# A change to a kernel

A Trainium2 kernel in raw Bass. Each change is traced through the code before it is run; then its result is given, and at the end why.

## The inputs

From the reference program:

~~~python
kernel_name = 'mk_gnn_resnorm_d4_gnn_r8_f0e264'
~~~

The reference program's inputs, by name, type and shape:

~~~text
x: float32 [1024, 512]
src: int32 [17408]
dst: int32 [17408]
edge_attr_32: float32 [17408, 32]
edge_attr_4: float32 [17408, 4]
edge_weight: float32 [17408]
L0_gnn_W_gcn: float32 [2, 512, 512]
L0_gnn_b_gcn: float32 [2, 512]
L0_gnn_W_mlp: float32 [2, 512, 512]
L0_gnn_b_mlp: float32 [2, 512]
L1_gnn_Ws: float32 [8, 512, 64]
L1_gnn_Wb: float32 [8, 64]
L1_gnn_a_w: float32 [8, 128]
L1_gnn_a_b: float32 [8]
L2_gnn_W_pre0: float32 [128, 128]
L2_gnn_b_pre0: float32 [128]
L2_gnn_W_pre1: float32 [128, 128]
L2_gnn_W_nd0: float32 [128, 128]
L2_gnn_b_nd0: float32 [128]
L2_gnn_W_nd1: float32 [128, 128]
L2_gnn_W_g1: float32 [256, 256]
L2_gnn_b_g1: float32 [256]
L2_gnn_W_g2: float32 [256, 256]
L2_gnn_b_g2: float32 [256]
L2_gnn_W_f1: float32 [32, 32]
L2_gnn_W_f2: float32 [32, 512]
L2_gnn_W_s1: float32 [384, 32]
L2_gnn_W_s2: float32 [32, 512]
L2_gnn_W_o0: float32 [128, 128]
L2_gnn_b_o0: float32 [128]
L2_gnn_W_o1: float32 [128, 128]
L3_gnn_wc: float32 [512, 512]
L3_gnn_wn: float32 [512, 512]
L3_gnn_bias: float32 [512]
~~~

## The kernel

This version passes the check below. Parts that the changes do not touch are left out, as marked.

~~~python
from contextlib import ExitStack
import concourse.bass as bass
from concourse import mybir
F32 = mybir.dt.float32
BF16 = mybir.dt.bfloat16
I32 = mybir.dt.int32
I16 = mybir.dt.int16
ALU = mybir.AluOpType
ACT = mybir.ActivationFunctionType
AX = mybir.AxisListType.X
P = 128
N = 1024
NB = N // P
D = 512
FB = D // P
E = 17408
TE = E // P
SUP = 256
TPS = SUP // P
S = E // SUP + NB - 1
T = S * TPS
# ... lines 22 to 25 left out
WIN = 4
REC = 39
R_SH, R_W, R_I, R_J = 32, 36, 37, 38
LAYERS = 2
HEADS, DH = 8, 64
MUL = 128
BIG = 1e30
# ... lines 33 to 35 left out
def sbuf(c, name, shape, dtype=F32, stack=None):
    return (stack or c.stack).enter_context(c.nc.sbuf_tensor(name, shape, dtype))
def psum(c, name, shape, stack, dtype=F32):
    return stack.enter_context(c.nc.psum_tensor(name, shape, dtype))
def semaphore(c, name):
    got = c.semaphores.enter_context(c.nc.semaphore(name))
    c.used.append(got)
    return got
# ... lines 44 to 52 left out
    count, before, mark, size = [0], [0], [0], [0]
    def chain(instruction):
        instruction.then_inc(finished, 1)
        count[0] += 1
        engine.wait_ge(finished, before[0] + count[0])
    def turn(i, per):
        before[0], mark[0], size[0] = i * per, count[0], per
    def close(turns):
        assert count[0] - mark[0] == size[0], (count[0] - mark[0], size[0])
        before[0], count[0] = 0, mark[0] + turns * size[0]
# ... lines 63 to 68 left out
    c.ident = sbuf(c, "ident", [P, P])
    c.before = sbuf(c, "before", [P, P])
    c.ones = sbuf(c, "ones", [P, P])
# ... lines 72 to 94 left out
def counts(c, j, i, n=1):
    return c.pair[:, j * NB + i:j * NB + i + n, 1, :]
def order_edges(c):
    nc = c.nc
    loaded, loaded_attr, step, attrs_in, attr32_in, filled, dummy_made = (semaphore(c, n) for n in (
        "edges_loaded", "attributes_loaded", "order_step", "attributes_copied", "attributes_32_loaded",
        "records_filled", "empty_record_made"))
    sums_ready, hot_ready, hot_w_ready, hot_used, perm_ready, weights_there = (semaphore(c, n) for n in (
# ... lines 103 to 106 left out
        semaphore(c, n) for n in ("totals_ready", "zero_made", "ratio_ready", "edges_placed", "matrices_cleared",
                                  "tiles_past", "keys_of_tiles", "low_digits_hot"))
    HR = 3
    with ExitStack() as stack:
        sb = lambda name, shape, dtype=F32: sbuf(c, name, shape, dtype, stack)
# ... lines 112 to 320 left out
    c.i_local = sbuf(c, "i_local", [P, T])
    c.pair = sbuf(c, "pair", [P, KEYS + WIN - 1, 2, P])
    c.numbers = sbuf(c, "numbers", [P, NB])
# ... lines 324 to 327 left out
    c.rows = c.nc.dram_tensor("records", [T * P, REC], F32, kind="Internal").ap()
    c.scattered = c.stack.enter_context(c.nc.semaphore("records_scattered"))
def build_adjacency(c):
# ... lines 331 to 333 left out
    RING = 3
    BY_VECTOR = 3
    step, hot_j_ready, hot_i_ready, weighted, built, added, decoded, wide, bias_ready, packed = (
        semaphore(c, n) for n in (
            "adjacency_step", "targets_hot", "sources_hot", "sources_weighted", "block_built", "block_added",
            "codes_split", "biases_wide", "bias_ready", "offsets_packed"))
    with ExitStack() as stack:
        sb = lambda name, shape, dtype=F32: sbuf(c, name, shape, dtype, stack)
# ... lines 342 to 355 left out
        with nc.Block() as block:
# ... lines 357 to 432 left out
            def _(pe):
# ... lines 434 to 440 left out
                for w in range(WINDOWS):
# ... lines 442 to 444 left out
                    to = built_ps[w % RING]
# ... lines 446 to 463 left out
def layer_norm(c, name, stack):
# ... lines 465 to 468 left out
    measured, variance_ready, root_ready = (
        semaphore(c, f"{what}_{name}") for what in ("blocks_measured", "variance_ready", "roots_ready"))
# ... lines 471 to 475 left out
    def scale(dve, chain, y, out):
# ... lines 477 to 490 left out
    stack = c.early_stack
# ... lines 492 to 502 left out
def load_gat_inputs(c, sp):
# ... lines 504 to 506 left out
    sp.dma_start(c.a_w, c.ins["L1_gnn_a_w"].partition_broadcast(P)).then_inc(c.gat_in, 16)
    sp.dma_start(c.a_b, c.ins["L1_gnn_a_b"].partition_broadcast(P)).then_inc(c.gat_in, 16)
def gcn_inputs(c):
    stack = c.gcn_stack
# ... lines 511 to 513 left out
    c.bias = sbuf(c, "bias_gcn", [P, LAYERS, D], F32, stack)
# ... lines 515 to 518 left out
    c.first_in = stack.enter_context(c.nc.semaphore("first_weights_loaded"))
    c.gcn_in = stack.enter_context(c.nc.semaphore("gcn_inputs_loaded"))
def load_gcn_weights(c, sp, l, loaded):
    sp.dma_start(c.w_gcn[:, l, :, :], c.ins["L0_gnn_W_gcn"][l].rearrange("(f p) o -> p f o", p=P)) \
        .then_inc(loaded, 16)
    sp.dma_start(c.w_mlp[:, l, :, :], c.ins["L0_gnn_W_mlp"][l].rearrange("(f p) o -> p f o", p=P)) \
        .then_inc(loaded, 16)
def load_gcn_inputs(c, sp):
    for l in range(LAYERS):
# ... lines 528 to 531 left out
        sp.dma_start(c.b_mlp[:, l, :], c.ins["L0_gnn_b_mlp"][l].partition_broadcast(P)).then_inc(c.gcn_in, 16)
    sp.dma_start(c.x[:], c.ins["x"].rearrange("(b p) d -> p b d", p=P)).then_inc(c.gcn_in, 16)
# ... lines 534 to 539 left out
def gcn(c):
    nc = c.nc
    layers = LAYERS
    deg_ready, safe_ready, root_ready, scaled, agg_ready, agg_out, out_ready, step, out_free = (
        semaphore(c, n) for n in ("degree_ready", "degree_safe", "degree_root", "gcn_scaled", "gcn_sums_ready",
                                  "gcn_sums_out", "gcn_out_ready", "gcn_step", "gcn_out_free"))
# ... lines 546 to 551 stand in the diff
        hs = sb("hs", [P, NB, D])
        degree = sb("degree", [P, NB])
        there = sb("there", [P, NB])
        root_p = sb("root_p", [P, NB])
        junk = sb("junk_gcn", [P, 2, P])
        agg = sb("agg", [P, FB, N])
        in_block = sb("in_block", [P, NB, TE])
# ... lines 559 to 569 left out
        measure, root, scale, measured = layer_norm(c, "gcn", stack)
        ps = [psum(c, f"gcn_ps{b}", [P, D], stack) for b in range(4)]
        deg_b = psum(c, "deg_b", [P, N], stack)
        out_ps = [psum(c, f"gcn_out_ps{b}", [P, D], stack) for b in range(2)]
        def find_places(dve, known):
            dve.wait_ge(sums_ready, 1)
# ... lines 576 to 592 left out
            nc.vector.tensor_copy(c.place_i[:], place[:]).then_inc(places_known, 1)
            known(nc.vector.tensor_scalar(c.block_of_sup[:], c.iota_sup[:], sup_end[:, 0:1], None, ALU.is_ge))
            for b in range(1, NB - 1):
# ... lines 596 to 601 stand in the diff
            for n in (1, 0):
                known(nc.vector.tensor_tensor(
                    each, c.w_s, c.a_w[:, :, n * DH:n * DH + DH].unsqueeze(1).to_broadcast([P, FB, HEADS, DH]),
# ... lines 605 to 611 left out
        with nc.Block() as block:
            @block.tensor
            def _(pe):
# ... lines 615 to 622 left out
                nc.tensor.matmul(ps[3][:, NB:2 * NB], c.ones[:], totals[:], start=True, stop=True) \
                    .then_inc(sums_ready, 1)
                for l in range(layers):
# ... lines 626 to 639 left out
                    for b in range(NB):
                        pe.wait_ge(agg_out, n + (FB if b < NB // 2 else 2 * FB))
                        if b >= 2 or l:
                            pe.wait_ge(out_free, l * NB + b - 1)
                        for k in range(FB):
# ... lines 645 to 650 stand in the diff
                nc.scalar.activation(root_p[:], root_p[:], ACT.Sqrt).then_inc(root_ready, 1)
                for l in range(layers):
                    for half in range(2):
                        for f in range(FB):
                            u = half * FB + f
                            if l and u == 0:
# ... lines 657 to 662 stand in the diff
                load_gat_inputs(c, sp)
                sp.wait_ge(c.gat_in, c.gat_inputs_in)
            @block.gpsimd
# ... lines 666 to 669 left out
            def _(dve):
# ... lines 671 to 691 left out
                nc.vector.reciprocal(root_p[:], root_p[:]).then_inc(safe_ready, 1)
                dve.wait_ge(root_ready, 1)
                chain(nc.vector.tensor_tensor(root_p[:], root_p[:], there[:], ALU.mult))
                for b in range(NB):
                    nc.vector.tensor_scalar(hs[:, b, :], c.x[:, b, :], root_p[:, b:b + 1], None, ALU.mult) \
# ... lines 697 to 702 stand in the diff
                        nc.vector.scalar_tensor_tensor(h[:, b % 4, :], out_ps[b % 2][:], root_p[:, b:b + 1],
                                                       c.bias[:, l, :], ALU.mult, ALU.add) \
                            .then_inc(out_free, 1)
# ... lines 706 to 715 left out
def gat(c):
# ... lines 717 to 720 left out
    (turned, turned_out, wx_ready, wx_out, set_up, atleast_made, mask_made, logs_ready, lnready, rows_ready, rows_taken,
     s_stored, step, sloped, topped, probs_ready, probs_turned, probs_out, sums_ready, heads_out, cols_ready, t_ready,
     leaked, records_back) = (semaphore(c, "gat_" + n) for n in (
# ... lines 724 to 726 left out
    turned_by = probs_out, semaphore(c, "gat_probs_out_dve")
# ... lines 728 to 730 left out
    s_arrived = [semaphore(c, f"gat_s_arrived_{h}") for h in range(HEADS)]
    s_rows = c.nc.dram_tensor("s_rows", [HEADS, N], F32, kind="Internal").ap()
    with ExitStack() as outer:
# ... lines 734 to 739 left out
        measure, root, scale, measured = layer_norm(c, "gat", outer)
        with ExitStack() as stack, nc.Block() as block:
            sb = lambda name, shape, dtype=F32: sbuf(c, name, shape, dtype, stack)
            AHEAD = 3
            x_t = sb("x_t", [P, FB, N])
            atleast = sb("atleast", [P, AHEAD, NB, P])
            s_row = sb("s_row", [HEADS, N])
            ps = [psum(c, f"gat_ps{b}", [P, 4, P], stack) for b in range(4)]
# ... lines 748 to 828 left out
        with ExitStack() as stack, nc.Block() as block:
# ... lines 830 to 847 left out
            def _(act):
                def slope(n):
# ... lines 850 to 854 left out
                    nc.scalar.activation(z[:, n % ZS, :], s_all[:, h, :], ACT.Identity, bias=t_low[:, h, b:b + 1],
                                         scale=0.2).then_inc(sloped, 1)
                def exponential(n):
# ... lines 858 to 860 left out
                    nc.scalar.activation(prob[:, n % ES, :], z[:, n % ZS, :], ACT.Exp, bias=top[:, n:n + 1],
                                         scale=-1.0).then_inc(probs_ready, 1)
# ... lines 863 to 903 left out
            def _(dve):
                chain, _, _ = chained(dve, step)
                def highest(n):
# ... lines 907 to 914 left out
                    nc.vector.tensor_tensor_reduce(out=zed, in0=log_num(b), in1=zed,
                                                   scale=-1.0, scalar=0.1 * BIG, op0=ALU.add, op1=ALU.min,
                                                   accum_out=top[:, n:n + 1]).then_inc(topped, 1)
                def take_turned(n):
                    dve.wait_ge(probs_turned, n + 1)
                    if n >= PS:
                        dve.wait_ge(sums_ready, n - PS + 1)
                    nc.vector.tensor_copy(prob_t[:, n % PS, :, :], turn_ps[n % 2][:]) \
                        .then_inc(turned_by[n % HEADS in ON_DVE], 1)
                def take_heads(b):
                    got = sum_ps[b % 2][:, :, 0:4 * (DH + 1)].rearrange("p k (j d) -> p k j d", d=DH + 1)
                    d = den[:, b % 2, :].rearrange("p (k j) -> p k j", j=4)
                    dve.wait_ge(sums_ready, (b + 1) * HEADS)
# ... lines 928 to 945 left out
HID = 32
Q_AT, P1_AT, X_AT = 0, HID, HID + 3 * MUL
# ... lines 948 to 951 left out
UNROLL = 6
# ... lines 953 to 956 left out
                stage(u - lag)
def interaction(c):
    nc = c.nc
# ... lines 960 to 987 stand in the diff
        near_rows = sb("near_rows", [P, NB, X_AT])
        rest = sb("near_rest", [P, 2, X_AT])
        w_pre = sb("w_pre", [P, 2, MUL])
# ... lines 991 to 1043 stand in the diff
            chain, _, _ = chained(pool, rest_step)
            for b in range(NB):
                pool.wait_ge(first_part, b + 1)
                r = rest[:, b % 2, :]
                chain(nc.gpsimd.tensor_tensor(r, near_rows[:, b, :], c.near[:, b, 0, :], ALU.subtract))
                chain(nc.gpsimd.tensor_copy(c.near[:, b, 1, :], r))
# ... lines 1050 to 1060 stand in the diff
                to = ps[b % 4][:].rearrange("p (f n) -> p f n", f=4)
                nc.tensor.transpose(to[:, 0, :], c.x[:, b, 0:MUL], c.ident[:])
                vectors = c.x[:, b, MUL:D].rearrange("p (u m) -> p m u", m=3)
# ... lines 1064 to 1091 stand in the diff
                nc.tensor.matmul(to[:, Q_AT:Q_AT + HID], p0_t[:, cut], c.w_s1[:, 0, :], start=True, stop=False)
                nc.tensor.matmul(to[:, Q_AT:Q_AT + HID], p0_t[:, cut], c.w_s1[:, 1, :], start=False, stop=True)
                for m in range(3):
# ... lines 1095 to 1157 stand in the diff
            nc.vector.scalar_tensor_tensor(
# ... lines 1159 to 1203 stand in the diff
    BY_DVE = tuple(tuple(m for m in range(3) if m not in taken) for taken in BY_ACT)
    SLOTS = 8
    ADDED, RAW = 4, 7
    def freed(engine, signal, u, ring, per=1):
        if u >= ring:
            engine.wait_ge(signal, (u - ring + 1) * per)
    with ExitStack() as stack, nc.Block() as block:
        sb = lambda name, shape, dtype=F32: sbuf(c, name, shape, dtype, stack)
        far_node = sb("far_node", [P, T], I32)
        half = sb("half", [P, 1])
# ... lines 1214 to 1273 left out
        def _(pe):
# ... lines 1275 to 1284 left out
            def turn(u):
# ... lines 1286 to 1293 left out
                last.then_inc(turned, 1)
            def hidden(u):
                pe.wait_ge(turned_out, u * 2 + 2)
                pe.wait_ge(q_ready, u + 1)
                nc.tensor.matmul(hid_ps[0:TPS * HID, :], c.w_f1[:], attr_t, start=True, stop=True)
                to = [hid_ps[(TPS + k) * HID:(TPS + k + 1) * HID, :] for k in range(TPS)]
# ... lines 1300 to 1305 left out
                last.then_inc(hid_ready, 1)
            def filters(u):
                pe.wait_ge(soft_shifted, u + 1)
                freed(pe, weights_ready, u, 1)
                for n, to in ((0, f_ps[:, 0, :]), (1, f_ps[:, 1, :]), (2, s_ps[:, 0, :]), (3, s_ps[:, 1, :])):
                    rows = slice(n * HID, n * HID + HID)
# ... lines 1312 to 1323 left out
            def add_second(u):
                of, n = msg[u % 2], 1 + len(BY_ACT[1])
                nc.tensor.matmul(sum_ps[:, 0:n * MUL], hot[:, u % 2, 1, :], of[:, 1, ADDED:ADDED + n, :], start=False,
                                 stop=False)
                nc.tensor.matmul(sum_ps[:], hot[:, u % 2, 1, :], of[:, 1, 0:FB, :], start=False, stop=True) \
                    .then_inc(sums_ready, 1)
# ... lines 1330 to 1336 stand in the diff
                freed(act, hid_ready, u, 1)
                nc.scalar.mul(inner_t, inner_ps.rearrange("p (k e) -> p k e", k=TPS), 1.0 / 3.0).then_inc(turned_out, 1)
                nc.scalar.copy(attr_t, attr_ps).then_inc(turned_out, 1)
            def take_hidden(u):
                act.wait_ge(hid_ready, u + 1)
                freed(act, filtered, u, 1)
                to = soft[:]
                nc.scalar.activation(to, hid_ps, ACT.Abs).then_inc(soft_step, 1)
                act.wait_ge(soft_step, u * 3 + 1)
                nc.scalar.activation(to, to, ACT.Exp, scale=-1.0).then_inc(soft_step, 1)
                act.wait_ge(soft_step, u * 3 + 2)
                nc.scalar.activation(to, to, ACT.Ln, scale=0.5, bias=half[:, 0:1]).then_inc(soft_step, 1)
            def take_filter(u):
# ... lines 1350 to 1354 left out
                to = weight[:, b, :, :, :].rearrange("p k (a o) v -> p k o a v", a=2)
                for k in range(TPS):
                    t = u * TPS + k
                    nc.scalar.activation(to[:, k, 0, :, :], got[:, k, 0, :, :], ACT.Copy,
                                         scale=c.recs[:, t, R_SH:R_SH + 1]).then_inc(filter_out, 1)
                    nc.scalar.copy(to[:, k, 1, :, :], got[:, k, 1, :, :]).then_inc(filter_out, 1)
            def scale_vectors(u):
                act.wait_ge(ip_ready, u * 2 + 2)
                r = u % UNROLL
                for k in range(TPS):
                    for m in range(3):
                        at = R_SH + 1 + m
                        last = nc.scalar.activation(
                            far[:, r, k, m * MUL:(m + 1) * MUL], far[:, r, k, (4 + m) * MUL:(5 + m) * MUL], ACT.Copy,
                            scale=c.recs[:, u * TPS + k, at:at + 1])
                last.then_inc(dots_ready, 1)
            def scale_firsts(u):
                act.wait_ge(firsts_ready, u + 1)
                for k in range(TPS):
                    for m in BY_ACT[k]:
                        at = R_SH + 1 + m
                        last = nc.scalar.activation(msg[u % 2][:, k, ADDED + 1 + m, :], msg[u % 2][:, k, RAW, :],
                                                    ACT.Copy, scale=c.recs[:, u * TPS + k, at:at + 1])
                last.then_inc(vectors_ready, 1)
            staged([(4, take_filter), (3, take_turned), (5, scale_firsts), (3, take_hidden), (4, scale_vectors)])
# ... lines 1380 to 1388 stand in the diff
                freed(dve, hid_ready, u, 3)
                nc.vector.tensor_scalar(hot_t[:, u % 3, :], places[:, u % 3, :], c.iota_col[:, 0:1], None,
                                        ALU.is_equal).then_inc(hot_t_ready, 1)
            def one_hot(u):
                freed(dve, sums_ready, u, 2)
# ... lines 1394 to 1398 left out
            def product(u):
                dve.wait_ge(near_ready, u + 1)
                for k in range(TPS):
                    dve.wait_ge(arrived[(u * TPS + k) % (UNROLL * TPS)], u // UNROLL * 16 + 16)
                to = far[:, u % UNROLL, :, 0:3 * MUL]
                nc.vector.tensor_tensor(to, near_ps[:, :, 0:3 * MUL], to, ALU.mult).then_inc(prod_ready, 1)
# ... lines 1405 to 1420 left out
            def messages(u):
# ... lines 1422 to 1431 left out
                nc.vector.tensor_tensor(scaled(0), scaled(0), scaled(1), ALU.add).then_inc(step, 1)
                dve.wait_ge(step, u * 2 + 1)
                nc.vector.tensor_tensor(scaled(0), scaled(0), scaled(2), ALU.add).then_inc(step, 1)
# ... lines 1435 to 1442 left out
                dve.wait_ge(step, u * 2 + 2)
                nc.vector.tensor_tensor(of[:, :, 0, :], scaled(0), weight[:, u % 2, :, 3, :], ALU.mult) \
                    .then_inc(msgs_ready, 1)
            def take_sums(u):
                block = block_of(u)
                dve.wait_ge(sums_ready, u + 1)
                freed(dve, sums_added, u, 1)
                to = c.sums[:, bass.ds(block, 1), :, :]
                nc.vector.tensor_tensor(to, to, sum_ps[:].rearrange("p (o f v) -> p o f v", o=1, f=FB), ALU.add) \
                    .then_inc(sums_added, 1)
            staged([(4, shift), (2, product), (7, take_sums), (5, messages), (6, block_of), (5, one_hot),
# ... lines 1454 to 1461 stand in the diff
        measure, root, scale, measured = layer_norm(c, "interaction", stack)
        ps = [psum(c, f"inter_ps{b}", [P, D], stack) for b in range(4)]
        ps_out = [psum(c, f"inter_out_ps{b}", [P, D], stack) for b in range(4)]
# ... lines 1465 to 1474 stand in the diff
                chain(nc.vector.tensor_tensor(scalars[:, b % 2, :], got[:, 0:MUL], c.b_o[:], ALU.add))
                vectors = c.x[:, b, MUL:D].rearrange("p (u m) -> p m u", m=3)
                nc.vector.scalar_tensor_tensor(vectors, vectors, 2.0, got[:, MUL:D].rearrange("p (m u) -> p m u", m=3),
                                               ALU.mult, ALU.add)
                chain(nc.vector.scalar_tensor_tensor(c.x[:, b, 0:MUL], c.x[:, b, 0:MUL], 2.0, scalars[:, b % 2, :],
# ... lines 1480 to 1483 left out
        def _(act):
            for b in range(NB):
                act.wait_ge(turned, b + 1)
                nc.scalar.copy(sums_t[:, :, b * P:b * P + P], ps[b % 4][:].rearrange("p (f n) -> p f n", f=4)) \
                    .then_inc(turned_out, 1)
            root(act)
# ... lines 1490 to 1496 stand in the diff
                    last = nc.tensor.transpose(ps[b % 4][:, f * P:f * P + P], c.sums[:, b, f, :],
                                               c.ident[:])
                last.then_inc(turned, 1)
            for b in range(NB):
                pe.wait_ge(turned_out, b + 1)
# ... lines 1502 to 1506 left out
                last.then_inc(out_ready, 1)
def graph_conv(c):
    nc = c.nc
    (loaded, scaled, turned, turned_out, agg_ready, agg_out, biased, out_ready, out_taken, measured, settled, padded,
     rooted, normed, stored) = (semaphore(c, "conv_" + n) for n in (
         "loaded", "rows_scaled", "turned", "turned_out", "sums_ready", "sums_out", "biased", "out_ready", "out_taken",
         "measured", "moments_ready", "variance_ready", "root_ready", "normed", "stored"))
    inverted = semaphore(c, "conv_inverted")
    with ExitStack() as stack, nc.Block() as block:
        sb = lambda name, shape, dtype=F32: sbuf(c, name, shape, dtype, stack)
        w_c = sb("w_c", [P, FB, D])
        w_n = sb("w_n", [P, FB, D])
        bias = sb("bias", [P, D])
        counted = sb("counted_rows", [P, 4, D])
        x_t = sb("x_t_conv", [P, FB, N])
# ... lines 1522 to 1531 left out
        def _(sp):
            for to, name in ((w_c, "L3_gnn_wc"), (w_n, "L3_gnn_wn")):
                sp.dma_start(to[:], c.ins[name].rearrange("(f p) o -> p f o", p=P)).then_inc(loaded, 16)
# ... lines 1535 to 1540 left out
        def _(pe):
# ... lines 1542 to 1562 left out
            for b in range(NB):
                cut = slice(b * P, b * P + P)
# ... lines 1565 to 1620 left out
        c.nc, c.stack, c.semaphores, c.used = nc, stack, ExitStack(), []
        c.ins, c.out = ins, out
# ... lines 1623 to 1660 left out
~~~

## The check

Each version is built for the chip and then run in the instruction-level simulator with its race detector on. The run must end, and the outputs must be finite and agree with the reference within bounds. A version can fail by a data race, a semaphore race, a deadlock, NaN or inf, wrong values, a read of memory that it has not written, or a refusal by the build. The simulator fills memory that was never written with NaN and refuses most reads of bytes that still belong to an earlier tile.

## Change 1, to the kernel above

~~~diff
--- before.py
+++ after.py
@@ -546,6 +546,8 @@
     degrees_turned = semaphore(c, "degrees_turned")
     again, totals_ready, sums_ready, counts_out, supers_known, places_known = (semaphore(c, n) for n in (
         "records_step", "record_totals", "record_prefix", "record_counts_out", "supers_known", "places_known"))
+    numbers_summed, numbers_ready, numbers_out = (semaphore(c, n) for n in (
+        "numbers_summed", "numbers_ready", "numbers_out"))
     with ExitStack() as stack:
         sb = lambda name, shape, dtype=F32: sbuf(c, name, shape, dtype, stack)
         h = sb("h", [P, 4, D])
@@ -596,6 +598,13 @@
                 known(nc.vector.tensor_scalar(sup_ge[:], c.iota_sup[:], sup_end[:, b:b + 1], None, ALU.is_ge))
                 known(nc.vector.tensor_tensor(c.block_of_sup[:], c.block_of_sup[:], sup_ge[:], ALU.add))
             known(nc.vector.tensor_copy(c.block_reg[:], c.block_of_sup[:]))
+        by_target = in_block[:].rearrange("p b t -> p (b t)")[:, 0:N]
+        def sum_counts(dve):
+            to = by_target.rearrange("p (b i) -> p b i", i=P)
+            nc.vector.tensor_tensor(to, counts(c, 0, 0, NB), counts(c, 1, 0, NB), ALU.add).then_inc(numbers_summed, 1)
+            for k in range(2, NB):
+                dve.wait_ge(numbers_summed, k - 1)
+                nc.vector.tensor_tensor(to, to, counts(c, k, 0, NB), ALU.add).then_inc(numbers_summed, 1)
         def fold_scores(dve, known):
             dve.wait_ge(c.gat_in, c.gat_inputs_in)
             each = h[:].rearrange("p f (h d) -> p f h d", d=DH)
@@ -645,6 +654,11 @@
                             last = nc.tensor.matmul(out_ps[b % 2][:], agg[:, k, b * P:b * P + P],
                                                     c.w_gcn[:, l, k, :], start=(k == 0), stop=(k == FB - 1))
                         last.then_inc(out_ready, 1)
+                pe.wait_ge(numbers_summed, NB - 1)
+                for b in range(NB):
+                    last = nc.tensor.matmul(ps[3][:, b:b + 1], by_target[:, b * P:b * P + P], c.ones[:, 0:1],
+                                            start=True, stop=True)
+                last.then_inc(numbers_ready, 1)
             @block.scalar
             def _(act):
                 act.wait_ge(safe_ready, 1)
@@ -657,6 +671,8 @@
                                 act.wait_ge(out_ready, l * NB)
                             act.wait_ge(agg_ready, l * 2 * FB + u + 1)
                             nc.scalar.copy(agg[:, f, half * D:half * D + D], ps[u % 4][:]).then_inc(agg_out, 1)
+                act.wait_ge(numbers_ready, 1)
+                nc.scalar.copy(c.numbers[:], ps[3][:, 0:NB]).then_inc(numbers_out, 1)
                 root(act)
             @block.sync
             def _(sp):
@@ -697,6 +713,7 @@
                         .then_inc(scaled, 1)
                 find_places(dve, known)
                 fold_scores(dve, known)
+                sum_counts(dve)
                 for l in range(layers):
                     for b in range(NB):
                         dve.wait_ge(out_ready, l * NB + b + 1)
@@ -960,28 +977,28 @@
     with ExitStack() as stack:
         c.far = nc.dram_tensor("far_rows", [N, FAR], F32, kind="Internal").ap()
         c.local_rows = nc.dram_tensor("local_rows", [T * P], BF16, kind="Internal").ap()
-        c.own = sbuf(c, "own_rows", [P, NB, D], F32, stack)
         c.near = sbuf(c, "near_parts", [P, NB, PARTS, X_AT], BF16, stack)
         c.w_o = sbuf(c, "w_o", [P, 2, MUL], F32, stack)
         c.b_o = sbuf(c, "b_o", [P, MUL], F32, stack)
         c.w_s1 = sbuf(c, "w_s1", [P, 3, HID], F32, stack)
         c.w_f1 = sbuf(c, "w_f1", [TPS * HID, TPS * HID], F32, stack)
         c.w_2 = sbuf(c, "w_2", [2 * TPS * HID, 4 * MUL], F32, stack)
+        c.sums = c.pair[:, 0:NB * FB, 0, :].rearrange("p (b f) v -> p b f v", f=FB)
         interaction_nodes(c)
-        c.sums = c.pair[:, 0:NB * FB, 0, :].rearrange("p (b f) v -> p b f v", f=FB)
         interaction_edges(c)
         interaction_out(c)
 def interaction_nodes(c):
     nc = c.nc
-    (loaded, turned, turned_out, step, square_ready, norm_ready, g1_ready, g1_out, act_ready, hid_ready, g2_ready,
-     g_ready, xg_ready, p0_ready, p0_out, near_ready, near_out, self_ready, table_ready, stored, exp_ready) = (
+    (front_in, back_in, late_in, turned, turned_out, step, square_ready, norm_ready, g1_ready, hid_ready, g2_ready,
+     gate_ready, xg_ready, p0_ready, p0_out, near_ready, near_out, self_ready, table_ready, stored) = (
         semaphore(c, "node_" + n) for n in (
-            "loaded", "turned", "turned_out", "step", "square_ready", "norm_ready", "g1_ready", "g1_out",
-            "neg_bias", "hidden_ready", "g2_ready", "g_ready", "gated", "p0_ready", "p0_out", "near_ready",
-            "near_out", "self_ready", "table_ready", "stored", "exp_ready"))
-    f1_cleared, first_part, rest_step = (semaphore(c, "node_" + n) for n in ("f1_cleared", "first_part", "rest_step"))
-    numbers_ready, numbers_out = (semaphore(c, "node_" + n) for n in ("numbers_ready", "numbers_out"))
+            "front_loaded", "back_loaded", "late_loaded", "turned", "turned_out", "step", "square_ready",
+            "norm_ready", "g1_ready", "hidden_ready", "g2_ready", "gate_ready", "gated", "p0_ready", "p0_out",
+            "near_ready", "near_out", "self_ready", "table_ready", "stored"))
+    f1_cleared, first_part, rest_step, own_biased = (semaphore(c, "node_" + n) for n in (
+        "f1_cleared", "first_part", "rest_step", "own_biased"))
     places_turned, places_out, places_made = (semaphore(c, "places_" + n) for n in ("turned", "out", "made"))
+    FRONT, BACK, LATE = 16 * 5, 16 * 6, 16 * 9
     with ExitStack() as stack, nc.Block() as block:
         sb = lambda name, shape, dtype=F32: sbuf(c, name, shape, dtype, stack)
         tile_rows = sb("tile_rows", [P, 2, P], BF16)
@@ -991,53 +1008,57 @@
         w_nd = sb("w_nd", [P, 2, MUL])
         w_g = sb("w_g", [P, 2, 2, 2 * MUL])
         b_g = sb("b_g", [P, 2, 2])
-        b_g_neg = sb("b_g_neg", [P, 2])
         b_pre = sb("b_pre", [P, 1])
         b_nd = sb("b_nd", [P, MUL])
         x_t = sb("x_t4", [P, 4, N])
+        x_gated = sb("x_gated", [P, 3, N])
         length = sb("length", [P, N])
-        hidden, gate = (c.pair[:, n * 2 * NB:(n + 1) * 2 * NB, 0, :].rearrange("p (o b) i -> p o b i", o=2)
-                        for n in range(2))
+        square = sb("square", [P, 2, D])
+        hidden = c.pair[:, NB * FB:NB * FB + 2 * NB, 0, :].rearrange("p (o b) i -> p o b i", o=2)
+        gate = c.pair[:, NB * FB + 2 * NB:NB * FB + 3 * NB, 0, :]
         blocked = lambda ap: ap.rearrange("p (b i) -> p b i", i=P)
-        expo = sb("expo", [P, 2, D])
         p0_t = sb("p0_t", [P, N])
         ps = [psum(c, f"node_ps{b}", [P, D], stack) for b in range(8)]
         cols = dict(allow_slow_non_contiguous=True)
+        cut_of = lambda half: slice(half * D, half * D + D)
+        blocks_of = lambda half: slice(half * FB, half * FB + FB)
         @block.sync
         def _(sp):
-            loads = [(w_pre[:, 0, :], "W_pre0"), (w_pre[:, 1, :], "W_pre1"), (w_nd[:, 0, :], "W_nd0"),
-                     (w_nd[:, 1, :], "W_nd1"), (c.w_o[:, 0, :], "W_o0"), (c.w_o[:, 1, :], "W_o1"),
-                     (c.w_2[0:HID, :], "W_f2"), (c.w_2[HID:2 * HID, :], "W_f2"),
-                     (c.w_2[2 * HID:3 * HID, :], "W_s2"), (c.w_2[3 * HID:4 * HID, :], "W_s2")]
-            for to, name in loads:
-                sp.dma_start(to, c.ins["L2_gnn_" + name]).then_inc(loaded, 16)
-            sp.dma_start(c.w_s1[:], c.ins["L2_gnn_W_s1"].rearrange("(a p) h -> p a h", p=P)).then_inc(loaded, 16)
-            for n, name in enumerate(("g1", "g2")):
-                sp.dma_start(w_g[:, n, :, :], c.ins["L2_gnn_W_" + name].rearrange("(a p) h -> p a h", p=P)) \
-                    .then_inc(loaded, 16)
-                sp.dma_start(b_g[:, n, :], c.ins["L2_gnn_b_" + name].rearrange("(a p) -> p a", p=P), **cols) \
-                    .then_inc(loaded, 16)
-            sp.dma_start(b_pre[:], c.ins["L2_gnn_b_pre0"].rearrange("(a p) -> p a", p=P), **cols) \
-                .then_inc(loaded, 16)
-            sp.dma_start(b_nd[:], c.ins["L2_gnn_b_nd0"].partition_broadcast(P)).then_inc(loaded, 16)
-            sp.dma_start(c.b_o[:], c.ins["L2_gnn_b_o0"].partition_broadcast(P)).then_inc(loaded, 16)
-            sp.wait_ge(f1_cleared, 1)
-            for k in range(TPS):
-                sp.dma_start(c.w_f1[k * HID:k * HID + HID, k * HID:k * HID + HID], c.ins["L2_gnn_W_f1"]) \
-                    .then_inc(loaded, 16)
+            ins = lambda name: c.ins["L2_gnn_" + name]
+            sp.dma_start(w_pre[:, 0, :], ins("W_pre0")).then_inc(front_in, 16)
+            sp.dma_start(b_pre[:], ins("b_pre0").rearrange("(a p) -> p a", p=P), **cols).then_inc(front_in, 16)
+            sp.dma_start(c.w_s1[:], ins("W_s1").rearrange("(a p) h -> p a h", p=P)).then_inc(front_in, 16)
+            sp.dma_start(w_pre[:, 1, :], ins("W_pre1")).then_inc(front_in, 16)
+            sp.dma_start(w_g[:, 0, :, :], ins("W_g1").rearrange("(a p) h -> p a h", p=P)).then_inc(front_in, 16)
+            for n, name in enumerate(("b_g1", "b_g2")):
+                sp.dma_start(b_g[:, n, :], ins(name).rearrange("(a p) -> p a", p=P), **cols).then_inc(back_in, 16)
+            sp.dma_start(w_g[:, 1, :, :], ins("W_g2").rearrange("(a p) h -> p a h", p=P)).then_inc(back_in, 16)
+            sp.dma_start(w_nd[:, 0, :], ins("W_nd0")).then_inc(back_in, 16)
+            sp.dma_start(w_nd[:, 1, :], ins("W_nd1")).then_inc(back_in, 16)
+            sp.dma_start(b_nd[:], ins("b_nd0").partition_broadcast(P)).then_inc(back_in, 16)
             sp.wait_ge(places_out, 2)
             for n in range(2):
                 t0, t1 = n * P, min(T, n * P + P)
                 sp.dma_start(c.local_rows[t0 * P:t1 * P].rearrange("(t e) -> t e", e=P),
                              tile_rows[0:t1 - t0, n, :]).then_inc(stored, 16)
+            for k, name in enumerate(("W_f2", "W_f2", "W_s2", "W_s2")):
+                sp.dma_start(c.w_2[k * HID:k * HID + HID, :], ins(name)).then_inc(late_in, 16)
+            sp.dma_start(c.w_o[:, 0, :], ins("W_o0")).then_inc(late_in, 16)
+            sp.dma_start(c.w_o[:, 1, :], ins("W_o1")).then_inc(late_in, 16)
+            sp.dma_start(c.b_o[:], ins("b_o0").partition_broadcast(P)).then_inc(late_in, 16)
+            sp.wait_ge(f1_cleared, 1)
+            for k in range(TPS):
+                sp.dma_start(c.w_f1[k * HID:k * HID + HID, k * HID:k * HID + HID], ins("W_f1")).then_inc(late_in, 16)
             rows = c.far.rearrange("(b p) r -> p b r", p=P)
             sp.wait_ge(near_out, NB)
             sp.dma_start(rows[:, :, 0:X_AT - P1_AT], near_rows[:, :, P1_AT:X_AT]).then_inc(stored, 16)
-            for b in range(0, NB, 2):
-                sp.wait_ge(table_ready, b + 2)
-                sp.dma_start(rows[:, b:b + 2, X_AT - P1_AT:], c.own[:, b:b + 2, :]).then_inc(stored, 16)
-            sp.wait_ge(stored, 16 * (3 + NB // 2))
-        all_loaded = 16 * 20
+            for b in range(NB):
+                sp.wait_ge(own_biased, b + 1)
+                sp.wait_ge(table_ready, b + 1)
+                sp.dma_start(rows[:, b, X_AT - P1_AT:].rearrange("p (f v) -> p f v", v=MUL),
+                             c.sums[:, b, :, :]).then_inc(stored, 16)
+            sp.wait_ge(late_in, LATE)
+            sp.wait_ge(stored, 16 * (3 + NB))
         @block.gpsimd
         def _(pool):
             nc.gpsimd.memset(c.w_f1[:], 0.0).then_inc(f1_cleared, 1)
@@ -1050,11 +1071,6 @@
                 chain(nc.gpsimd.tensor_tensor(c.near[:, b, 2, :], r, c.near[:, b, 1, :], ALU.subtract))
         @block.tensor
         def _(pe):
-            pe.wait_ge(places_made, 1)
-            for n in range(2):
-                t0, t1 = n * P, min(T, n * P + P)
-                nc.tensor.transpose(ps[6 + n][0:t1 - t0, 0:P], c.i_local[:, t0:t1], c.ident[:]) \
-                    .then_inc(places_turned, 1)
             for b in range(NB):
                 if b >= 4:
                     pe.wait_ge(turned_out, b - 3)
@@ -1064,28 +1080,20 @@
                 for m in range(3):
                     last = nc.tensor.transpose(to[:, 1 + m, :], vectors[:, m, :], c.ident[:])
                 last.then_inc(turned, 1)
-            for b in range(NB):
-                for k in range(NB):
-                    last = nc.tensor.matmul(ps[5][:, b:b + 1], counts(c, k, b), c.ones[:, 0:1], start=(k == 0),
-                                            stop=(k == NB - 1))
-            last.then_inc(numbers_ready, 1)
+            pe.wait_ge(places_made, 1)
+            for n in range(2):
+                t0, t1 = n * P, min(T, n * P + P)
+                nc.tensor.transpose(ps[6 + n][0:t1 - t0, 0:P], c.i_local[:, t0:t1], c.ident[:]) \
+                    .then_inc(places_turned, 1)
             pe.wait_ge(turned_out, NB)
-            pe.wait_ge(loaded, all_loaded)
-            pe.wait_ge(numbers_out, 1)
+            pe.wait_ge(front_in, FRONT)
             for half in range(2):
-                nc.tensor.matmul(ps[4 + half][:], w_pre[:, 0, :], x_t[:, 0, half * D:half * D + D],
-                                 start=True, stop=True).then_inc(p0_ready, 1)
-            pe.wait_ge(norm_ready, 1)
-            for o in range(2):
-                for half in range(2):
-                    cut = slice(half * D, half * D + D)
-                    nc.tensor.matmul(ps[2 * o + half][:], w_g[:, 0, 0, o * P:o * P + P], x_t[:, 0, cut],
-                                     start=True, stop=False)
-                    nc.tensor.matmul(ps[2 * o + half][:], w_g[:, 0, 1, o * P:o * P + P], length[:, cut],
-                                     start=False, stop=True).then_inc(g1_ready, 1)
-            pe.wait_ge(p0_out, 2)
-            pe.wait_ge(places_out, 2)
-            for b in range(NB):
+                nc.tensor.matmul(ps[4 + half][:], w_pre[:, 0, :], x_t[:, 0, cut_of(half)], start=True, stop=True) \
+                    .then_inc(p0_ready, 1)
+            def near_rows_of(b):
+                if b == 0:
+                    pe.wait_ge(p0_out, 2)
+                    pe.wait_ge(places_out, 2)
                 if b >= 4:
                     pe.wait_ge(near_out, b - 3)
                 to, cut = ps[4 + b % 4], slice(b * P, b * P + P)
@@ -1095,63 +1103,104 @@
                     last = nc.tensor.matmul(to[:, P1_AT + m * MUL:P1_AT + (m + 1) * MUL], x_t[:, 1 + m, cut],
                                             w_pre[:, 1, :], start=True, stop=True)
                 last.then_inc(near_ready, 1)
-            pe.wait_ge(hid_ready, 4)
-            for o in range(2):
-                for half in range(2):
+            def gate_first(half):
+                pe.wait_ge(norm_ready, half + 1)
+                for o in range(2):
+                    nc.tensor.matmul(ps[2 * o + half][:], w_g[:, 0, 0, o * P:o * P + P], x_t[:, 0, cut_of(half)],
+                                     start=True, stop=False)
+                    nc.tensor.matmul(ps[2 * o + half][:], w_g[:, 0, 1, o * P:o * P + P], length[:, cut_of(half)],
+                                     start=False, stop=True).then_inc(g1_ready, 1)
+            def gate_second(half):
+                if half == 0:
+                    pe.wait_ge(back_in, BACK)
+                pe.wait_ge(hid_ready, 2 * half + 2)
+                for o in (1, 0):
                     for k in range(2):
                         last = nc.tensor.matmul(ps[2 * o + half][:], w_g[:, 1, k, o * P:o * P + P],
-                                                hidden[:, k, half * FB:half * FB + FB, :], start=(k == 0), stop=(k == 1))
+                                                hidden[:, k, blocks_of(half), :], start=(k == 0), stop=(k == 1))
                     last.then_inc(g2_ready, 1)
-            pe.wait_ge(g_ready, 4)
-            pe.wait_ge(xg_ready, 3)
-            for b in range(NB):
-                if b >= 4:
+            def own_rows_of(b):
+                half = b // FB
+                pe.wait_ge(gate_ready, half + 1)
+                pe.wait_ge(xg_ready, 3 * half + 3)
+                if b < 4:
+                    pe.wait_ge(near_out, NB)
+                else:
+                    pe.wait_ge(own_biased, b - 3)
                     pe.wait_ge(table_ready, b - 3)
-                to, cut = ps[b % 4], slice(b * P, b * P + P)
-                nc.tensor.matmul(to[:, 0:MUL], gate[:, 0, b, :], w_nd[:, 0, :], start=True, stop=True)
+                to, cut = ps[4 + b % 4], slice(b * P, b * P + P)
+                nc.tensor.matmul(to[:, 0:MUL], gate[:, b, :], w_nd[:, 0, :], start=True, stop=True)
                 for m in range(3):
-                    last = nc.tensor.matmul(to[:, (1 + m) * MUL:(2 + m) * MUL], x_t[:, 1 + m, cut], w_nd[:, 1, :],
+                    last = nc.tensor.matmul(to[:, (1 + m) * MUL:(2 + m) * MUL], x_gated[:, m, cut], w_nd[:, 1, :],
                                             start=True, stop=True)
                 last.then_inc(self_ready, 1)
+            near_rows_of(0)
+            near_rows_of(1)
+            gate_first(0)
+            near_rows_of(2)
+            gate_first(1)
+            near_rows_of(3)
+            near_rows_of(4)
+            gate_second(0)
+            near_rows_of(5)
+            near_rows_of(6)
+            gate_second(1)
+            near_rows_of(7)
+            for b in range(NB):
+                own_rows_of(b)
         @block.scalar
         def _(act):
+            def near_out_of(b):
+                act.wait_ge(near_ready, b + 1)
+                nc.scalar.copy(near_rows[:, b, :], ps[4 + b % 4][:, 0:X_AT]).then_inc(near_out, 1)
+                act.wait_ge(near_out, b + 1)
+                nc.scalar.copy(c.near[:, b, 0, :], near_rows[:, b, :]).then_inc(first_part, 1)
+            def norm(half):
+                act.wait_ge(square_ready, half + 1)
+                nc.scalar.activation(length[:, cut_of(half)], length[:, cut_of(half)], ACT.Sqrt,
+                                     scale=1.0 / 3.0).then_inc(norm_ready, 1)
+            def silu(half):
+                if half == 0:
+                    act.wait_ge(back_in, BACK)
+                for o in range(2):
+                    act.wait_ge(g1_ready, 2 * half + o + 1)
+                    nc.scalar.activation(hidden[:, o, blocks_of(half), :], blocked(ps[2 * o + half][:]), ACT.Silu,
+                                         bias=b_g[:, 0, o:o + 1]).then_inc(hid_ready, 1)
+            def gate_scalars(half):
+                act.wait_ge(g2_ready, 2 * half + 2)
+                nc.scalar.activation(gate[:, blocks_of(half), :], blocked(ps[half][:]), ACT.Identity,
+                                     bias=b_g[:, 1, 0:1]).then_inc(gate_ready, 1)
+            for b in range(NB):
+                act.wait_ge(turned, b + 1)
+                nc.scalar.copy(x_t[:, :, b * P:b * P + P], ps[b % 4][:].rearrange("p (f n) -> p f n", f=4)) \
+                    .then_inc(turned_out, 1)
             for n in range(2):
                 tiles = min(T, n * P + P) - n * P
                 act.wait_ge(places_turned, n + 1)
                 nc.scalar.copy(tile_rows[0:tiles, n, :], ps[6 + n][0:tiles, 0:P]).then_inc(places_out, 1)
-            for b in range(NB):
-                act.wait_ge(turned, b + 1)
-                nc.scalar.copy(x_t[:, :, b * P:b * P + P], ps[b % 4][:].rearrange("p (f n) -> p f n", f=4)) \
-                    .then_inc(turned_out, 1)
-            act.wait_ge(numbers_ready, 1)
-            nc.scalar.copy(c.numbers[:], ps[5][:, 0:NB]).then_inc(numbers_out, 1)
-            act.wait_ge(loaded, all_loaded)
+            norm(0)
+            act.wait_ge(front_in, FRONT)
             for half in range(2):
                 act.wait_ge(p0_ready, half + 1)
-                nc.scalar.activation(p0_t[:, half * D:half * D + D], ps[4 + half][:], ACT.Identity,
+                nc.scalar.activation(p0_t[:, cut_of(half)], ps[4 + half][:], ACT.Identity,
                                      bias=b_pre[:, 0:1]).then_inc(p0_out, 1)
-            act.wait_ge(square_ready, 1)
-            nc.scalar.activation(length[:], length[:], ACT.Sqrt, scale=1.0 / 3.0).then_inc(norm_ready, 1)
-            act.wait_ge(act_ready, 1)
-            for o in range(2):
-                for half in range(2):
-                    u = 2 * o + half
-                    act.wait_ge(g1_ready, u + 1)
-                    if u >= 2:
-                        act.wait_ge(hid_ready, u - 1)
-                    nc.scalar.activation(expo[:, half, :], ps[u][:], ACT.Exp, bias=b_g_neg[:, o:o + 1],
-                                         scale=-1.0).then_inc(exp_ready, 1)
-            for b in range(NB):
-                act.wait_ge(near_ready, b + 1)
-                nc.scalar.copy(near_rows[:, b, :], ps[4 + b % 4][:, 0:X_AT]).then_inc(near_out, 1)
-                act.wait_ge(near_out, b + 1)
-                nc.scalar.copy(c.near[:, b, 0, :], near_rows[:, b, :]).then_inc(first_part, 1)
-            for o in range(2):
-                for half in range(2):
-                    u = 2 * o + half
-                    act.wait_ge(g2_ready, u + 1)
-                    nc.scalar.activation(gate[:, o, half * FB:half * FB + FB, :], blocked(ps[u][:]), ACT.Identity,
-                                         bias=b_g[:, 1, o:o + 1]).then_inc(g_ready, 1)
+            norm(1)
+            near_out_of(0)
+            near_out_of(1)
+            silu(0)
+            near_out_of(2)
+            silu(1)
+            near_out_of(3)
+            near_out_of(4)
+            near_out_of(5)
+            gate_scalars(0)
+            near_out_of(6)
+            near_out_of(7)
+            gate_scalars(1)
+            for b in range(NB):
+                act.wait_ge(self_ready, b + 1)
+                nc.scalar.copy(c.sums[:, b, 1:FB, :], ps[4 + b % 4][:, MUL:D].rearrange("p (f v) -> p f v", v=MUL)) \
+                    .then_inc(table_ready, 1)
         @block.vector
         def _(dve):
             chain, _, _ = chained(dve, step)
@@ -1159,45 +1208,37 @@
                 c.i_local[:].rearrange("p (s k) -> p s k", k=TPS),
                 c.block_of_sup[:].unsqueeze(2).to_broadcast([P, S, TPS]), -float(P),
                 c.recs[:, :, R_I].rearrange("p (s k) -> p s k", k=TPS), ALU.mult, ALU.add).then_inc(places_made, 1)
-            dve.wait_ge(loaded, all_loaded)
-            nc.vector.tensor_scalar(b_g_neg[:], b_g[:, 0, :], -1.0, None, ALU.mult).then_inc(act_ready, 1)
+            for half in range(2):
+                cut = cut_of(half)
+                dve.wait_ge(turned_out, FB * half + FB)
+                chain(nc.vector.tensor_tensor(length[:, cut], x_t[:, 1, cut], x_t[:, 1, cut], ALU.mult))
+                for m in (2, 3):
+                    chain(nc.vector.tensor_tensor(square[:, half, :], x_t[:, m, cut], x_t[:, m, cut], ALU.mult))
+                    last = nc.vector.tensor_tensor(length[:, cut], length[:, cut], square[:, half, :], ALU.add)
+                    if m == 2:
+                        chain(last)
+                last.then_inc(square_ready, 1)
+            for half in range(2):
+                dve.wait_ge(back_in, BACK)
+                dve.wait_ge(g2_ready, 2 * half + 1)
+                for m in range(3):
+                    nc.vector.scalar_tensor_tensor(x_gated[:, m, cut_of(half)], ps[2 + half][:], b_g[:, 1, 1:2],
+                                                   x_t[:, 1 + m, cut_of(half)], ALU.add, ALU.mult).then_inc(xg_ready, 1)
+            dve.wait_ge(late_in, LATE)
             chain(nc.vector.tensor_scalar(c.w_2[0:TPS * HID, 3 * MUL:], c.w_2[0:TPS * HID, 3 * MUL:], 3.0 ** -0.5, None,
                                           ALU.mult))
-            dve.wait_ge(turned_out, NB)
-            chain(nc.vector.tensor_tensor(length[:], x_t[:, 1, :], x_t[:, 1, :], ALU.mult))
-            square = hidden[:, 0, :, :]
-            for m in (2, 3):
-                chain(nc.vector.tensor_tensor(square, blocked(x_t[:, m, :]), blocked(x_t[:, m, :]), ALU.mult))
-                last = nc.vector.tensor_tensor(blocked(length[:]), blocked(length[:]), square, ALU.add)
-                if m == 2:
-                    chain(last)
-            last.then_inc(square_ready, 1)
-            for o in range(2):
-                for half in range(2):
-                    u = 2 * o + half
-                    dve.wait_ge(exp_ready, u + 1)
-                    e = expo[:, half, :]
-                    chain(nc.vector.tensor_scalar(e, e, 1.0, None, ALU.add))
-                    chain(nc.vector.reciprocal(e, e))
-                    nc.vector.scalar_tensor_tensor(hidden[:, o, half * FB:half * FB + FB, :], blocked(ps[u][:]),
-                                                   b_g[:, 0, o:o + 1], blocked(e), ALU.add, ALU.mult).then_inc(hid_ready, 1)
-            dve.wait_ge(near_ready, NB)
-            dve.wait_ge(g_ready, 4)
-            for m in range(3):
-                nc.vector.tensor_tensor(blocked(x_t[:, 1 + m, :]), blocked(x_t[:, 1 + m, :]), gate[:, 1, :, :], ALU.mult) \
-                    .then_inc(xg_ready, 1)
             for b in range(NB):
                 dve.wait_ge(self_ready, b + 1)
-                chain(nc.vector.tensor_tensor(c.own[:, b, 0:MUL], ps[b % 4][:, 0:MUL], b_nd[:], ALU.add))
-                nc.vector.tensor_copy(c.own[:, b, MUL:D], ps[b % 4][:, MUL:D]).then_inc(table_ready, 1)
+                nc.vector.tensor_tensor(c.sums[:, b, 0, :], ps[4 + b % 4][:, 0:MUL], b_nd[:], ALU.add) \
+                    .then_inc(own_biased, 1)
 def interaction_edges(c):
     nc = c.nc
     (hot_t_ready, near_ready, prod_ready, ip_ready, turned, turned_out, hid_ready, soft_step, soft_shifted, filtered,
      filter_out, weights_ready, dots_ready, thirds_ready, firsts_ready, vectors_ready, step, msgs_ready, hot_ready,
-     sums_ready, sums_added, sums_cleared, index_made, q_ready) = (semaphore(c, "edge_" + n) for n in (
+     sums_ready, sums_added, half_made, index_made, q_ready) = (semaphore(c, "edge_" + n) for n in (
          "onehots_turned", "near", "products", "inner", "turned", "turned_out", "hidden", "softplus_step", "shifted",
          "filtered", "filter_out", "weights", "dots", "thirds", "firsts", "vectors", "step", "messages", "onehots",
-         "sums", "added", "sums_cleared", "indices_made", "near_scalars"))
+         "sums", "added", "half_made", "indices_made", "near_scalars"))
     arrived = c.gathered
     places_arrived = [semaphore(c, f"places_arrived_{g}") for g in range(3)]
     BY_ACT = ((0, 1), (0,))
@@ -1330,7 +1371,7 @@
             staged([(4, filters), (3, turn), (6, add_first), (3, hidden), (1, gather_near), (6, add_second)])
         @block.scalar
         def _(act):
-            act.wait_ge(sums_cleared, 2)
+            act.wait_ge(half_made, 1)
             nc.scalar.preload_act_table_set("natural_log_exp_and_others")
             def take_turned(u):
                 act.wait_ge(turned, u + 1)
@@ -1380,9 +1421,7 @@
         @block.vector
         def _(dve):
             nc.vector.tensor_copy(far_node[:], c.recs[:, :, R_J]).then_inc(index_made, 1)
-            nc.vector.memset(c.sums, 0.0).then_inc(sums_cleared, 1)
-            nc.vector.memset(half[:], 0.5).then_inc(sums_cleared, 1)
-            dve.wait_ge(sums_cleared, 2)
+            nc.vector.memset(half[:], 0.5).then_inc(half_made, 1)
             def one_hot_turned(u):
                 dve.wait_ge(places_arrived[u % 3], u // 3 * 16 + 16)
                 freed(dve, near_ready, u, 3)
@@ -1454,8 +1493,8 @@
                     (0, one_hot_turned), (4, weigh)])
 def interaction_out(c):
     nc = c.nc
-    own_added, turned, turned_out, out_ready, step = (semaphore(c, "inter_out_" + n) for n in (
-        "own_added", "turned", "turned_out", "ready", "step"))
+    turned, turned_out, out_ready, step = (semaphore(c, "inter_out_" + n) for n in (
+        "turned", "turned_out", "ready", "step"))
     with ExitStack() as stack, nc.Block() as block:
         sums_t = sbuf(c, "sums_t", [P, 4, N], F32, stack)
         scalars = sbuf(c, "scalars", [P, 2, MUL], F32, stack)
@@ -1465,10 +1504,6 @@
         @block.vector
         def _(dve):
             chain, _, _ = chained(dve, step)
-            for b in range(NB):
-                nc.vector.tensor_tensor(c.sums[:, b, :, :], c.sums[:, b, :, :],
-                                        c.own[:, b, :].rearrange("p (f v) -> p f v", f=FB), ALU.add) \
-                    .then_inc(own_added, 1)
             for b in range(NB):
                 dve.wait_ge(out_ready, b + 1)
                 got = ps_out[b % 4]
@@ -1490,7 +1525,6 @@
         @block.tensor
         def _(pe):
             for b in range(NB):
-                pe.wait_ge(own_added, b + 1)
                 if b >= 4:
                     pe.wait_ge(turned_out, b - 3)
                 for f in range(4):
~~~

### Trace

1. The hunks, in order.
 - gcn: three semaphores (`numbers_summed`, `numbers_ready`, `numbers_out`).
 - gcn: `by_target`, a view of `in_block`, and `sum_counts`.
 - gcn PE: eight matmuls into `ps[3][:, 0:8]`. ACT: copy to `c.numbers`. DVE: call of `sum_counts`.
 - interaction: `c.own` goes, and `c.sums` (c.pair rows 0..31, plane 0) is defined before the nodes.
 - nodes: semaphores renamed, loads split into FRONT/BACK/LATE, new `x_gated` and `square`, `hidden`/`gate` moved in c.pair, PE/ACT/DVE work reordered in halves, Silu replaces Exp plus reciprocal.
 - edges: the memset of `c.sums` goes, `sums_cleared` becomes `half_made`.
 - out: the add of `c.own` and `own_added` go.

2. `sum_counts`. `in_block` holds NB*TE = 8*136 = 1088 floats per partition, so `[:, 0:N]` with N = 1024 fits. The first add brings `numbers_summed` to 1. k=2 waits 1, k=4 waits 3, k=7 waits 6. The last add makes 7, and PE waits NB - 1 = 7. Every in-place add follows a wait on its predecessor. Is `in_block` still being read? The printed DVE work of `find_places`, apart from the copy to `c.place_i`, passes through `known`, which waits after each instruction; the lines that read `in_block` are left out. Printed lines show no reader on another engine.

3. Value of `numbers`. `counts(c, k, 0, NB)` is [P, 8, 128]. Summing over k and then over partitions by the ones column gives the same double sum as the old accumulation, on the same partition and column. The counts are small integers, exact in fp32. `c.numbers` is allocated beside `c.pair`, outside this block, so it outlives gcn.

4. Bank of `ps[3]` in gcn. ACT reads it for u = 3 and u = 7. For b >= 4 PE waits `agg_out` for n + 2*FB, so all eight copies of that layer are complete before the new matmuls if n is the layer base (its line is left out). Each of the eight matmuls starts and stops on its own column, so the bit clearing on `start=True` loses no partial sum. ACT reads after `numbers_ready`. ACT's wait comes after its layer loop, and DVE's adds precede its own layer loop, so no cycle arises.

5. Load counts. Front: W_pre0, b_pre0, W_s1, W_pre1, W_g1 = 5, FRONT = 80. Back: two b_g, W_g2, two W_nd, b_nd = 6, BACK = 96. Late: four w_2 pieces, two w_o, b_o, TPS = 2 pieces of w_f1 = 9, LATE = 144. Each wait is for a full total, so the Trainium skill's warning about partial DMA counts on one semaphore does not bite. PE waits FRONT before `w_pre`, `w_s1` and `w_g[:,0]`, and BACK before `w_g[:,1]` and `w_nd`. ACT waits FRONT for `b_pre` and BACK for `b_g`. DVE waits BACK for `b_g` and `b_nd`, and LATE for `w_2`.

6. Squares. DVE waits `turned_out` 4 for half 0 and 8 for half 1, matching 512 columns = 4 blocks. Length is chained, square m=2 is chained, the add is chained, square m=3 is chained, and the last add increments `square_ready`. Halves use separate parts of `length` and `square`. ACT's `norm(half)` waits half + 1. PE's `gate_first` waits `norm_ready` half + 1.

7. Banks 0..3. They hold the transposes until `turned_out` NB, for which PE waits. `gate_first(0)` writes ps[0], ps[2]; `gate_first(1)` writes ps[1], ps[3]. `g1_ready` runs 1, 2, 3, 4 in half-major order, matching `2 * half + o + 1`. `gate_second(0)` waits `hid_ready` 2, when Silu has read ps[0] and ps[2]; `gate_second(1)` waits 4. It runs o=1 first: `g2_ready` 1 releases DVE on ps[2], 2 releases ACT on ps[0]; then 3 on ps[3] and 4 on ps[1]. DVE and ACT read different banks here.

8. Banks 4..7. `p0` uses 4 and 5, places use 6 and 7; `near_rows_of(0)` waits both outputs. For b=4 it waits `near_out` 1, for b=7 it waits 4. `own_rows_of(b)` waits `near_out` 8 for b < 4. For b=4 it waits `own_biased` 1 and `table_ready` 1, for b=7 it waits 4 and 4. Both readers of a bank are covered before the overwrite.

9. Does the interleave deadlock? PE: near 0, 1, first 0, near 2, first 1, near 3, 4, second 0, near 5, 6, second 1, near 7. ACT: out 0, 1, silu 0, out 2, silu 1, out 3, 4, 5, scalars 0, out 6, 7, scalars 1. At out 5 ACT needs near 5, which needs `near_out` 2 and `second(0)`; both inputs precede on ACT. At scalars 0 `g2_ready` 2 is already behind near 5. Near 6 and 7 need `near_out` 3 and 4, already given. SP's late loads wait only `places_out` and `f1_cleared`. The order closes.

10. Memory aliases. `c.sums` takes rows 0..31 of plane 0, `hidden` 32..47, `gate` 48..55; they are disjoint. `counts` reaches row 63 in plane 1, so the row dimension covers 55. Plane 0 held gcn's adjacency and then gat's `log_num`, whose blocks have ended. `x_t[:, 1 + m]` is no longer overwritten, so near matmuls and gating may overlap. SBUF: `c.own` returns 16 KiB, `x_gated` takes 12 KiB, and `square` replaces `expo` at 4 KiB, so the nodes do not grow.

11. Silu equals the former (g + b) / (1 + exp(-(g + b))), with the bias applied before the function. Silu is among the ScalarE functions that the Trainium skill lists. `x_gated` is (ps + b_g[:,1,1]) * x_t: one PSUM input, one SBUF tensor, a legal form. The column o=1 bias matches the old `gate[:, 1]`.

12. The own rows. ACT waits `self_ready` b+1 and reads `ps[4 + b % 4][:, MUL:D]`; DVE waits the same value and reads `[:, 0:MUL]` of the same bank. Nothing orders the two reads. The Trainium skill, in its PSUM page, says that ScalarE and VectorE reads of one bank and quadrant at the same time collide on silicon. Is it a failure under the check? Both accesses only read, at disjoint columns, and the outputs go to disjoint parts of `c.sums[:, b]`; a race over data needs a write. A detector that counts bank sharing between reads would report it, and that remains the real doubt.

13. Table and sums. SP waits both `own_biased` and `table_ready` at b+1, then stores `c.sums[:, b]` as 4*128 = 512 columns, the order of the old own row. `stored` reaches 16*(2+1+8) = 16*11, equal to 3 + NB. SP waits for it before the block ends, so `take_sums` cannot overwrite bytes still being stored. Every element is written: f=0 by DVE, f=1..3 by ACT. Starting from the own rows instead of zero and adding later gives the same sum apart from rounding, so removal of the memset and of the `c.own` add belong together.

14. `half_made` reaches 1 and ACT waits 1. DVE's removed wait covered `c.sums` and `half`; the printed user of `half` is ACT. In the out block PE reads `c.sums` with no wait, but all writers belong to an earlier block. The remaining `chain` count there starts fresh.

15. Weighing: counts, aliases and banks close. The riskiest new access is the paired read of `ps[4 + b % 4]` by ACT and DVE; its overwrite is closed by `pe.wait_ge(own_biased, b - 3)` with `pe.wait_ge(table_ready, b - 3)`. The unordered read pair could be counted as a bank conflict, which would be B. The forecast leans to a pass, with that reservation.

Verdict before the run: it passes the check (chance of passing: 62 in 100).

### Result

The version failed with a data race.

~~~text
PsumBankConflict: PSUM bank conflict (core 0): Activation READ(node_ps4) and the earlier DVE READ(node_ps4) both use PSUM bank 4, partitions 0-31, and nothing orders them: the earlier instruction is DVE instruction #827 and engine Activation is only synchronized with DVE instructions through #822.
Prior Instruction I-9471 : DVE TensorTensor wait:S[node_self_ready]>=1 out=[dt.float32@pair_set:[[17152, 128], [1, 128]]] in=[dt.float32@node_ps4_set:[[512, 128], [1, 128]], dt.float32@b_nd_set:[[128, 128], [1, 128]]] op=AluOpType.add  update:S[node_own_biased]++1
Current Instruction I-9419 : ACT TensorCopy wait:S[node_self_ready]>=1 out=[dt.float32@pair_set+256:[[17152, 128], [256, 3], [1, 128]]] in=[dt.float32@node_ps4_set+128:[[512, 128], [1, 384]]]  update:S[node_table_ready]++1
~~~

## Trying a fix

Step 12 found it. The message's Activation READ (I-9419) and DVE READ (I-9471) of `node_ps4` both wait only `node_self_ready` >= 1; ACT is synchronized with DVE through #822, not #827. ACT's read must also wait for `own_biased`, which DVE's read increments.

~~~diff
--- before.py
+++ after.py
@@ -1200,4 +1200,5 @@
             for b in range(NB):
                 act.wait_ge(self_ready, b + 1)
+                act.wait_ge(own_biased, b + 1)
                 nc.scalar.copy(c.sums[:, b, 1:FB, :], ps[4 + b % 4][:, MUL:D].rearrange("p (f v) -> p f v", v=MUL)) \
                     .then_inc(table_ready, 1)
~~~

`own_biased` reaches b + 1 only after DVE has read the bank for block b, so ACT's read follows it, and PE overwrites only after `own_biased` and `table_ready`. DVE waits for no ACT work after `gate_scalars(1)`, and `late_in` depends on nothing in this loop, so no cycle appears. The node block's other paired evacuation, `ps[2 + half]` by DVE and `ps[half]` by ACT, uses different banks. What remains is a hidden later fault, such as one among the left-out readers of `in_block`, or a difference in the Silu values. Chance of passing: 83 in 100.

The patched version passed the check.

The pass confirms that ACT's wait on `own_biased` removes the reported conflict and that Silu stays within bounds; the patched version was not run on a chip. It cures the fault, giving up the two engines' overlap on one block's bank; ACT's first copies now also wait behind DVE's `late_in`. "DVE waits for no ACT work after `gate_scalars(1)`" is false: `self_ready` 5 needs `table_ready` 1. Still no cycle arises.

## Why change 1 failed

Two engines may not use one PSUM bank and quadrant together, reads against reads and disjoint columns included; the message and the Trainium skill's PSUM page both give this rule. Before the change DVE alone read both parts of the bank.

A chip would be harmed too if the reads overlap: the skill page measured ScalarE and VectorE reads colliding, with an error status and mostly wrong data. This kernel on a chip: not run.

The trace in hindsight. Step 12 went wrong after finding the very pair. It weighed the pair with "a race over data needs a write", and kept only a doubt about a detector that counts bank sharing between reads. That rule was assumed: the run reports the bank conflict between two reads, and the skill page cited in the same step includes read against read.

Step 15 carried the error on with "counts, aliases and banks close". It is right that `pe.wait_ge(own_biased, b - 3)` with `pe.wait_ge(table_ready, b - 3)` closes the overwrite, but those waits order PE after both readers and do nothing between the readers. In the patched version ACT's own wait on `own_biased` does that.

The removed code shows the contrast: a `tensor_tensor` followed by a `tensor_copy`, both on DVE, emptied `ps[b % 4]`. The counts of steps 2, 5 and 13 hold on recounting: `numbers_summed` 7, FRONT 80, BACK 96, LATE 144 and `stored` 16 * 11.

To carry over. When a change lets two engines access one PSUM bank, to read or to write, check that a wait orders the two accesses or that they use different banks or different 32-partition quadrants; disjoint columns and the absence of a write do not excuse them.
